# A change to a kernel

A Trainium2 kernel in raw Bass. Each change is traced through the code before it is run; then its result is given, and at the end why.

## The inputs

From the reference program:

~~~python
kernel_name = 'mk_perceiver_d1_seqx_r4_b1d950'
~~~

The reference program's inputs, by name, type and shape:

~~~text
x: float32 [64, 32, 256]
ctx_1024: float32 [64, 257, 256]
L0_xattn_Wq: float32 [256, 256]
L0_xattn_bq: float32 [256]
L0_xattn_Wk: float32 [256, 256]
L0_xattn_bk: float32 [256]
L0_xattn_Wv: float32 [256, 256]
L0_xattn_bv: float32 [256]
L0_xattn_Wo: float32 [256, 256]
L0_xattn_bo: float32 [256]
L0_attn_norm_w: float32 [256]
L0_attn_in_proj_w: float32 [256, 5152]
L0_attn_conv_w: float32 [3072, 4]
L0_attn_conv_b: float32 [3072]
L0_attn_dt_bias: float32 [32]
L0_attn_A_log: float32 [32]
L0_attn_D: float32 [32]
L0_attn_gate_norm_w: float32 [2048]
L0_attn_out_proj_w: float32 [2048, 256]
L0_ffn_W1: float32 [1024, 256]
L0_ffn_b1: float32 [1024]
L0_ffn_W2: float32 [256, 1024]
L0_ffn_b2: float32 [256]
~~~

## The kernel

This version passes the check below. Parts that the changes do not touch are left out, as marked.

~~~python
from contextlib import ExitStack
import numpy as np
import concourse.bass as bass
from concourse import mybir
F32 = mybir.dt.float32
BF16 = mybir.dt.bfloat16
F32R = mybir.dt.float32r
ALU = mybir.AluOpType
ACT = mybir.ActivationFunctionType
AX = mybir.AxisListType
ds = bass.ds
P = 128
B, L, D = 64, 32, 256
S = 257
NH, HD = 16, 16
T = B * L
NT = T // P
BT = P // L
DC = D // P
KC = 2
SW = S + 1
# ... lines 22 to 24 left out
MH, MP = 32, 64
MG, MN = 8, 64
HPG = MH // MG
TAPS = 4
D_IN = MH * MP
CONV = D_IN + 2 * MG * MN
D_PROJ = D_IN + CONV + MH
CH = D_IN // P
CB = MG * MN // P
CC = CONV // P
# ... lines 35 to 37 left out
LOG_FLOOR = -200.0
QSCALE = float(HD) ** -0.5
FH = 4 * D
FC = FH // P
QB = 127.0
Q_EPS = 1e-5
ROUND = 1.5 * 2.0 ** 23
PASSES = ((0, 0), (1, 0), (0, 1))
def high_part(eng, out, x):
    return eng.tensor_copy(out.bitcast(F32R), x)
def low_part(eng, out, x, high):
    return eng.tensor_tensor(out.bitcast(F32R), x, high, ALU.subtract)
def wait(eng, sem, value):
    if not (isinstance(value, int) and value <= 0):
        eng.wait_ge(sem, value)
class Shared:
    def __init__(self, nc, ctx):
        def sb(name, shape, dt=F32):
            return ctx.enter_context(nc.sbuf_tensor(name, shape, dt))
        self.ident = sb("ident", [P, P])
        self.later = sb("later", [P, P])
# ... lines 59 to 65 stand in the diff
        self.conv_w = sb("conv_w", [P, CC, TAPS])
        self.conv_b = sb("conv_b", [P, CC])
        self.dskip = sb("dskip", [P, CH])
        self.dt_b = sb("dt_b", [P, MH])
# ... lines 70 to 77 stand in the diff
    n = 0
# ... lines 79 to 83 left out
    def select(t, pattern, base, mult, op=ALU.is_ge, fill=0.0):
# ... lines 85 to 88 left out
    later = sh.later[:, :].rearrange("p (b s) -> p b s", b=BT)
# ... lines 90 to 107 left out
        self.eng, self.sem, self.per = eng, sem, per
    def begin(self, u, before=0):
# ... lines 110 to 113 left out
    def settled(self, back=0):
        self.eng.wait_ge(self.sem, self.base + self.n - back)
    def end(self):
        assert self.n == self.per, (self.n, self.per)
def query_phase(nc, a, sh, at):
    NL = 4
    TL = NT // NL
    with ExitStack() as ctx:
        def sb(name, shape, dt=F32):
            return ctx.enter_context(nc.sbuf_tensor(name, shape, dt))
        def sem(name):
            return ctx.enter_context(nc.semaphore(name))
# ... lines 126 to 137 left out
        bqs = sb("bqs", [P, DC])
# ... lines 139 to 141 left out
        w1 = sb("w1", [P, FC, D])
# ... lines 143 to 148 stand in the diff
        wscale = sb("wscale", [P, 2])
        wrecip = sb("wrecip", [P, 2])
        pW = [ctx.enter_context(nc.psum_tensor(f"q_pW{i}", [P, 1024], BF16)) for i in range(2)]
        pS = ctx.enter_context(nc.psum_tensor("q_pS", [P, 512], F32))
        pT = ctx.enter_context(nc.psum_tensor("q_pT", [P, 2, 512], F32))
        pQ = ctx.enter_context(nc.psum_tensor("q_pQ", [P, 2, 512], F32))
        pV = ctx.enter_context(nc.psum_tensor("q_pV", [P, 512], F32))
        made, made_dve, in_w, in_bo, in_tail, in_v = (
            sem(n) for n in ("made", "made_dve", "in_w", "in_bo", "in_tail", "in_v"))
        in_x = [sem(f"in_x{i}") for i in range(NL)]
        stats_ok, mv_ok, var_ok, std_ok, rstd_ok, xn_ok, xnT_ps, xnT_ok, q_ps, q_ok, x_ok = (
            sem(n) for n in ("stats_ok", "mv_ok", "var_ok", "std_ok", "rstd_ok", "xn_ok", "xnT_ps", "xnT_ok",
# ... lines 161 to 167 stand in the diff
        x_rows = a["x"].rearrange("(t b) l d -> (b l) t d", b=BT)
        with nc.Block() as block:
            @block.sync
            def _(sp):
                for i in range(NL):
                    sp.dma_start(sh.x[:, i * TL:(i + 1) * TL, :], x_rows[:, i * TL:(i + 1) * TL, :]
                                 ).then_inc(in_x[i], 16)
                sp.dma_start(wq[:], a["wq"].rearrange("(c p) n -> p c n", p=P)).then_inc(in_w, 16)
                sp.dma_start(bq[:], a["bq"].rearrange("(c p) -> p c", p=P), allow_slow_non_contiguous=True).then_inc(in_w, 16)
                sp.dma_start(bo[:], a["bo"].partition_broadcast(P)).then_inc(in_bo, 16)
                sp.dma_start(w1[:], a["w1"].rearrange("(j p) n -> p j n", p=P)).then_inc(in_ffn, 16)
                sp.dma_start(w2[:], a["w2"].rearrange("(c p) n -> p c n", p=P)).then_inc(in_ffn, 16)
                sp.dma_start(tail_rows[:], a["ctx"][:, S - 1, :]).then_inc(in_tail, 16)
                sp.dma_start(wk[:], a["wk"].rearrange("(c p) n -> p c n", p=P)).then_inc(in_v, 16)
                sp.dma_start(wv[:], a["wv"].rearrange("(c p) n -> p c n", p=P)).then_inc(in_v, 16)
                sp.dma_start(at.wo[:], a["wo"].rearrange("(c p) n -> p c n", p=P)).then_inc(in_v, 16)
                sp.dma_start(at.bk[:], a["bk"].rearrange("(c p) -> p c", p=P), allow_slow_non_contiguous=True).then_inc(in_v, 16)
# ... lines 185 to 191 stand in the diff
                pool.memset(ones[:, :], 1.0).then_inc(ones_ok, 1)
                pool.wait_ge(in_bo, 16)
                for i in range(NL):
                    pool.wait_ge(xn_ok, (i + 1) * TL)
# ... lines 196 to 201 stand in the diff
                act.activation(bqs[:], bq[:], ACT.Copy, scale=QSCALE).then_inc(bqs_ok, 1)
# ... lines 203 to 205 left out
                def tokens_t(t, b):
                    act.wait_ge(xnT_ps, t + 1)
                    act.activation(xnT[:, b], pT[:, b, 0:D].rearrange("p (c n) -> p c n", c=DC),
                                   ACT.Copy).then_inc(xnT_ok, 1)
# ... lines 210 to 217 stand in the diff
                        tokens_t(2 * i + b + 1, 1 - b)
# ... lines 219 to 223 left out
                act.activation(tailT[:], pV[:, 0:DC * B].rearrange("p (c b) -> p c b", c=DC),
                               ACT.Copy).then_inc(tailT_ok, 1)
# ... lines 226 to 234 stand in the diff
                for t in range(NT):
                    if t % TL == 0:
# ... lines 237 to 345 left out
class Attention:
# ... lines 347 to 353 stand in the diff
        self.bk = sb("bk", [P, DC])
        self.bv = sb("bv", [P, D])
        self.tailT = sb("tailT", [P, 2, DC, B])
        self.qmask = sb("qmask", [P, 8])
# ... lines 358 to 360 left out
def attention_phase(nc, a, sh, at):
    with ExitStack() as ctx:
        def sb(name, shape, dt=F32):
            return ctx.enter_context(nc.sbuf_tensor(name, shape, dt))
        def ps(name):
            return ctx.enter_context(nc.psum_tensor(name, [P, 512], F32))
        def sem(name):
            return ctx.enter_context(nc.semaphore(name))
        NBUF = 4
        rows = sb("ctx_rows", [P, NBUF, KC * D])
# ... lines 371 to 378 stand in the diff
        rinv = sb("rinv", [P, 2, NG])
# ... lines 380 to 385 left out
        pX = [ps(f"a_pX{i}") for i in range(3)]
        pS = [ps(f"a_pS{i}") for i in range(2)]
# ... lines 388 to 390 left out
        in_rows = [sem(f"in_rows{i}") for i in range(NBUF)]
        in_vtb = [sem(f"in_vtb{i}") for i in range(NBUF)]
# ... lines 393 to 399 stand in the diff
        stats_ok = sem("a_stats_ok")
        (qbd_ok, tailpv_ok, omr_ok) = (sem("a_" + n) for n in ("qbd_ok", "tailpv_ok", "omr_ok"))
# ... lines 402 to 412 left out
        with nc.Block() as block:
            @block.sync
            def _(sp):
                def load(k, i):
                    sp.dma_start(rows[:, i, :], ctx_rows[ds(k, 1), :, :].rearrange("a p n -> p (a n)")
                                 ).then_inc(in_rows[i], 16)
                    sp.dma_start(vtb[:, i, :], at.vtail_dram[ds(k, 1), :].rearrange("a n -> (a n)")
# ... lines 420 to 426 stand in the diff
                    sp.dma_start(sh.gate_w[:], a["gate_w"].rearrange("(j p) -> p j", p=P)).then_inc(sh.in_p, 16)
                    sp.dma_start(sh.conv_w[:], a["conv_w"].rearrange("(j p) k -> p j k", p=P)).then_inc(sh.in_p, 16)
# ... lines 429 to 435 left out
                with sp.Fori(1, B // NBUF) as t:
                    for i in range(NBUF):
                        sp.wait_ge(ctxT_ps, t * NBUF + i - NBUF + 1)
                        sp.wait_ge(tailpv_ok, t * NBUF + i - NBUF + 1)
                        load(t * NBUF + i, i)
# ... lines 441 to 452 stand in the diff
                             ).then_inc(low_ok, 1)
# ... lines 454 to 464 left out
                def step(k, j, t):
                    if not isinstance(k, int) or k > 0:
                        tail_and_mask(k - 1, (j - 1) % 2, (j - 1) % NBUF)
                    if not (isinstance(k, int) and k == B - 1):
# ... lines 469 to 482 stand in the diff
                    act.activation(ctx_in[:, i, :, :], pX[0][:, :].rearrange("p (c s) -> p c s", c=DC), ACT.Copy
                                   ).then_inc(ctxT_ok, 1)
                def step(k, j, t):
                    more = not (isinstance(k, int) and k == B - 1)
# ... lines 487 to 502 left out
            def _(dve):
# ... lines 504 to 550 left out
                def step(k, j, t):
# ... lines 552 to 578 left out
                    if j == 2 and (not isinstance(t, int) or t > 0):
# ... lines 580 to 585 stand in the diff
                def last():
# ... lines 587 to 599 left out
            def _(pe):
# ... lines 601 to 632 left out
                def scores(k, i, g):
                    if g == 0:
# ... lines 635 to 642 stand in the diff
                    for g in range(2):
# ... lines 644 to 666 left out
                def project(k):
                    pe.wait_ge(oT_ok, k + 1)
                    for c in range(DC):
                        ins = pe.matmul(pY[:, D:2 * D], oT[:, c, :], at.wo[:, c, :],
                                        start=(c == 0), stop=(c == DC - 1))
                    ins.then_inc(y_ps, 1)
                def step(k, j, t):
# ... lines 674 to 699 left out
                    if j == 1 and (not isinstance(t, int) or t > 0):
                        project(k - 2)
# ... lines 702 to 708 stand in the diff
                values(0, 0)
# ... lines 710 to 719 left out
def mamba_phase(nc, a, sh):
    NU = NT // 2
    W2 = 2 * P
    with ExitStack() as ctx:
        def sb(name, shape, dt=F32):
            return ctx.enter_context(nc.sbuf_tensor(name, shape, dt))
        def sem(name):
            return ctx.enter_context(nc.semaphore("m_" + name))
        norm_w, gate_w, conv_w, conv_b, dskip, dt_b, a_log = (
            sh.norm_w, sh.gate_w, sh.conv_w, sh.conv_b, sh.dskip, sh.dt_b, sh.a_log)
# ... lines 730 to 735 stand in the diff
        vv = sb("m_vv", [P, 2, NT])
# ... lines 737 to 744 stand in the diff
        dtr = sb("dtr", [P, 2, MH])
        dtz = sb("dtz", [P, 2, MH])
        dtz2 = sb("dtz2", [P, 2, MH])
# ... lines 748 to 762 stand in the diff
        gr = sb("gr", [P, 2, MG])
        xt = sb("xt", [P, 2, 2, W2])
# ... lines 765 to 767 left out
        pA = ctx.enter_context(nc.psum_tensor("m_pA", [P, 512], F32))
        pC = [ctx.enter_context(nc.psum_tensor(f"m_pC{i}", [P, 512], F32)) for i in range(2)]
        pZ = ctx.enter_context(nc.psum_tensor("m_pZ", [P, 512], F32))
        pM = ctx.enter_context(nc.psum_tensor("m_pM", [P, 1024], F32))
        pT = [ctx.enter_context(nc.psum_tensor(f"m_pT{i}", [P, 512], F32)) for i in range(2)]
# ... lines 773 to 779 stand in the diff
        (sd_ok, xrT_ok, dtu_ok, dec_e, tap0_ok, silu_ok, z_ok, xt_ok, sq_ok, gsd_ok) = (
            sem(n) for n in ("sd_ok", "xrT_ok", "dtu_ok", "dec_e", "tap0_ok", "silu_ok", "z_ok", "xt_ok",
                             "sq_ok", "gsd_ok"))
        (r_ok, dec_ok, wp_ok, gate_ok, s2_ok) = (sem(n) for n in ("r_ok", "dec_ok", "wp_ok", "gate_ok", "s2_ok"))
        (xrT_ps, dt_ps, m_ps, conv_ps, z_ps, g_ps, xt_ps, y_ps, ss_ps, o_ps) = (
            sem(n) for n in ("xrT_ps", "dt_ps", "m_ps", "conv_ps", "z_ps", "g_ps", "xt_ps", "y_ps", "ss_ps",
                             "o_ps"))
        FREE = 1
        NPAR = 7 + 1
# ... lines 789 to 795 stand in the diff
# ... lines 796 to 803 left out
        def passes(body):
            def run(eng):
                with eng.Fori(0, NU - 1) as u:
                    body(u, True)
# ... lines 808 to 813 stand in the diff
                pool.memset(onecol[:, :], 0.0).then_inc(one_ok, 1)
                pool.wait_ge(one_ok, 2)
# ... lines 816 to 821 stand in the diff
# ... lines 822 to 824 left out
                def gate(u, g):
                    pool.wait_ge(yadd_ok, FREE + 2 * (MG * u + g + 1))
                    pool.wait_ge(z_ok, FREE + MG * u + g + 1)
                    z = sz[:, 2 * g:2 * g + 2, :]
                    pool.tensor_tensor(z, gg[:, g % 2, :, :], z, ALU.mult).then_inc(gate_ok, 1)
                def pair_sum(u, g):
                    pool.wait_ge(sq_ok, MG * u + g + 1)
# ... lines 832 to 847 stand in the diff
                        pool.tensor_tensor(d, d, dt[:, q, :].unsqueeze(2).broadcast_to((P, MH, L)),
# ... lines 849 to 861 left out
# ... lines 862 to 867 stand in the diff
                def tap0(u, s):
                    act.wait_ge(conv_ps, NCP * u + s + 1)
                    if s == 0:
                        wait(act, g_ps, 2 * u)
                    if s == AHEAD:
                        act.wait_ge(yadd_ok, FREE + 2 * MG * u)
                    for i in range(2):
                        j = 2 * pair(s) + i
                        act.activation(conv_out(j), pC[s % 2][:, i * W2:(i + 1) * W2], ACT.Identity,
                                       bias=conv_b[:, j:j + 1], scale=conv_w[:, j, TAPS - 1:TAPS]
                                       ).then_inc(tap0_ok, 1)
# ... lines 879 to 889 left out
                def silu_z(u, g):
                    act.wait_ge(z_ps, MG * u + g + 1)
                    act.activation(sz[:, 2 * g:2 * g + 2, :].rearrange("p j n -> p (j n)"), pZ[:, :],
                                   ACT.Silu).then_inc(z_ok, 1)
# ... lines 894 to 901 stand in the diff
                def dec_exp(u, q):
                    act.wait_ge(m_ps, 2 * u + q + 1)
# ... lines 904 to 918 left out
                def body(u, more):
                    tap0(u, AHEAD)
                    dec_exp(u, 0)
# ... lines 922 to 930 stand in the diff
                    silu(u, AHEAD + 1)
# ... lines 932 to 960 left out
                    if more:
                        tap0(u + 1, 3)
# ... lines 963 to 970 stand in the diff
            @block.vector
            def _(dve):
                own_ = Chain(dve, own, OWN)
                ts, tt, stt = dve.tensor_scalar, dve.tensor_tensor, dve.scalar_tensor_tensor
# ... lines 975 to 981 stand in the diff
                own_(ts(vv[:, 0, :], mv[:, :, 1], LN_EPS, None, ALU.add))
# ... lines 983 to 1000 left out
                def norms(u):
                    for q in range(2):
                        own_(ts(h[:, q, :], sh.x[:, ds(2 * u + q, 1), :].rearrange("p a d -> p (a d)"),
# ... lines 1004 to 1013 stand in the diff
                            dt_b[:, :].unsqueeze(1).broadcast_to((P, 2, MH)), ALU.add))
                    own_.settled()
                    stt(dtn[:], dtx[:], -1.0, dtx[:], ALU.mult, ALU.min).then_inc(nabs_ok, 1)
                def dt_series(u):
# ... lines 1018 to 1040 left out
                    own_(ts(dtz[:], dtr[:], LOG_FLOOR, None, ALU.max))
# ... lines 1042 to 1052 stand in the diff
                        for i in range(2):
# ... lines 1054 to 1101 left out
                def body(u, more):
                    own_.begin(u, before=ahead)
                    taps(u, AHEAD)
                    taps(u, AHEAD + 1)
# ... lines 1106 to 1111 stand in the diff
                    group_weights(u, 0)
                    taps(u, AHEAD + 3)
                    group_weights(u, 1)
                    for k in range(4, MG):
# ... lines 1116 to 1123 stand in the diff
                    group_weights(u, 7)
# ... lines 1125 to 1166 left out
            def _(pe):
                pe.wait_ge(sh.in_w, 32)
                def project(out, col):
                    for c in range(DC):
                        ins = pe.matmul(out, sh.w_in[:, c, col:col + P], xrT[:, c, :],
                                        start=(c == 0), stop=(c == DC - 1))
                    return ins
# ... lines 1174 to 1197 stand in the diff
                        pe.wait_ge(silu_ok, NCP * u + AHEAD)
# ... lines 1199 to 1201 left out
                    tok = slice(q * P, (q + 1) * P)
# ... lines 1203 to 1255 left out
                def head_t(u):
                    pe.wait_ge(xr_ok, 2 * u + 2)
                    if not isinstance(u, int):
                        pe.wait_ge(gv_ok, FREE + u - 1)
# ... lines 1260 to 1273 stand in the diff
                    gate(u, 0)
                    decays(u, 0)
# ... lines 1276 to 1287 stand in the diff
                        gate(u, k - 1)
# ... lines 1289 to 1317 left out
                for s in range(AHEAD):
# ... lines 1319 to 1325 stand in the diff
        def sb(name, shape, dt=F32):
            return ctx.enter_context(nc.sbuf_tensor("f_" + name, shape, dt))
        def pt(name, shape, dt=F32):
# ... lines 1329 to 1334 stand in the diff
        var = sb("var", [P, NT])
# ... lines 1336 to 1345 left out
        xr2 = sb("xr2", [P, 2])
        xk2 = sb("xk2", [P, 2])
# ... lines 1348 to 1351 left out
        ge = sb("ge", [P, 2, FH])
        q2a = sb("q2a", [P, 2, FH])
        q2 = sb("q2", [P, 2, FH])
        q2T = sb("q2T", [P, FC, P], BF16)
        xb = sb("xb", [P, NT, D])
        y = sb("y", [P, 2, D])
        pT1 = pt("pT1", [P, 512])
# ... lines 1359 to 1375 stand in the diff
                    step(t, t % 2)
# ... lines 1377 to 1386 left out
        def exists(t):
            return not isinstance(t, int) or 0 <= t < NT
# ... lines 1389 to 1394 stand in the diff
                    if exists(t - 2):
                        sp.wait_ge(y_ok, t - 1)
                        sp.dma_start(out_rows[ds(t - 2, 1), :, :].rearrange("a p d -> p (a d)"), y[:, b, :]
                                     ).then_inc(stored[b], 16)
                steps(step)(sp)
                for b in range(2):
                    sp.wait_ge(stored[b], 16 * (NT // 2))
            @block.gpsimd
            def _(pool):
                pool.wait_ge(in_b2, 16)
                for i in range(4):
                    n = NT // 4
                    x = sh.x[:, i * n:(i + 1) * n, :]
                    pool.tensor_tensor(xb[:, i * n:(i + 1) * n, :], x, b2[:, :].unsqueeze(1).broadcast_to((P, n, D)),
                                       ALU.add).then_inc(xb_ok, 1)
            @block.scalar
            def _(act):
                act.wait_ge(var_ok, 1)
                act.activation(sd[:, :], var[:, :], ACT.Sqrt).then_inc(sd_ok, 1)
                def step(t, b):
                    if exists(t - 2):
                        act.wait_ge(q2T_ps, t - 1)
                        act.activation(q2T[:, :, :].rearrange("p j n -> p (j n)"), pT2[:, :], ACT.Copy,
# ... lines 1418 to 1433 stand in the diff
                ts, tt, stt = dve.tensor_scalar, dve.tensor_tensor, dve.scalar_tensor_tensor
# ... lines 1435 to 1455 left out
                own_ = Chain(dve, own, OWN)
# ... lines 1457 to 1467 stand in the diff
                            dve.wait_ge(in_b1, 16)
                        wait(dve, ge_ok, t - 1)
# ... lines 1470 to 1487 left out
                    if first:
                        if not second:
                            own_.settled()
                        wait(dve, q1T_ps, t + 2)
# ... lines 1492 to 1498 stand in the diff
                            dve.wait_ge(xb_ok, 4)
                        wait(dve, stored[b], 8 * (t - b) - 16)
# ... lines 1501 to 1506 stand in the diff
                def begin():
# ... lines 1508 to 1513 left out
            def _(pe):
                def step(t, b):
# ... lines 1516 to 1522 left out
                    if exists(t + 1):
                        pe.wait_ge(q1T_ok, t + 2)
                        wait(pe, h1_ok, t + 1)
# ... lines 1526 to 1532 stand in the diff
                        pe.wait_ge(q1_ok, t + 3)
                        wait(pe, q1T_ok, t + 2)
# ... lines 1535 to 1538 left out
                    if exists(t - 2):
# ... lines 1540 to 1548 stand in the diff
    "wq": "L0_xattn_Wq", "bq": "L0_xattn_bq", "wk": "L0_xattn_Wk", "bk": "L0_xattn_bk",
# ... lines 1550 to 1555 left out
def build(nc, a, upto=4):
    with ExitStack() as ctx:
        sh = Shared(nc, ctx)
# ... lines 1559 to 1579 left out
~~~

## The check

Each version is built for the chip and then run in the instruction-level simulator with its race detector on. The run must end, and the outputs must be finite and agree with the reference within bounds. A version can fail by a data race, a semaphore race, a deadlock, NaN or inf, wrong values, a read of memory that it has not written, or a refusal by the build. The simulator fills memory that was never written with NaN and refuses most reads of bytes that still belong to an earlier tile.

## Change 1, to the kernel above

~~~diff
--- before.py
+++ after.py
@@ -59,7 +59,7 @@
         self.causal = sb("causal", [P, P])
         self.upto = sb("upto", [P, L])
         self.x = sb("x_all", [P, NT, D])
-        self.w_in = sb("w_in", [P, DC, D_PROJ])
+        self.w_in = sb("w_in", [P, DC, D_PROJ - D_IN])
         self.w_out = sb("w_out", [P, CH, D])
         self.norm_w = sb("norm_w", [P, DC])
         self.gate_w = sb("gate_w", [P, CH])
@@ -70,8 +70,8 @@
         self.a_log = sb("a_log", [P, MH])
         self.in_w = ctx.enter_context(nc.semaphore("in_mixer_w"))
         self.in_p = ctx.enter_context(nc.semaphore("in_mixer_p"))
-        self.w1T = sb("w1T", [P, DC, FH], BF16)
-        self.w2T = sb("w2T", [P, FC, D], BF16)
+        self.w1T_dram = nc.dram_tensor("w1T_dram", (P, DC, FH), BF16).ap()
+        self.w2T_dram = nc.dram_tensor("w2T_dram", (P, FC, D), BF16).ap()
         self.wq = sb("ffn_wq", [P, 2])
         self.stats = sb("x_stats", [P, NT, 6])
 def const_masks(pool, sh, qmask, omask, made):
@@ -143,6 +143,8 @@
         w2 = sb("w2", [P, DC, FH])
         wrow = (w1[:, :, :].rearrange("p j n -> p (j n)"), w2[:, :, :].rearrange("p c n -> p (c n)"))
         tern = sb("tern", [P, 2, FC * D], BF16)
+        w1T = sb("w1T", [P, DC, FH], BF16)
+        w2T = sb("w2T", [P, FC, D], BF16)
         identb = sb("identb", [P, P], BF16)
         ones = sb("ones", [P, P])
         wsum = sb("wsum", [P, 2])
@@ -161,7 +163,7 @@
                              "q_ps", "q_ok", "x_ok"))
         tailT_ps, tailT_ok, vtail_ps, vtail_ok, out_v, bqs_ok = (
             sem(n) for n in ("tailT_ps", "tailT_ok", "vtail_ps", "vtail_ok", "out_v", "bqs_ok"))
-        high_ok, low_ok = sem("high_ok"), sem("low_ok")
+        high_ok, low_ok, qlow_ok, out_wT = (sem(n) for n in ("high_ok", "low_ok", "qlow_ok", "out_wT"))
         in_ffn, ones_ok, id_ok, wsum_ok, wsum_ps, setup, tern_ok, wT_ps, wT_ok = (
             sem(n) for n in ("in_ffn", "ones_ok", "id_ok", "wsum_ok", "wsum_ps", "setup", "tern_ok", "wT_ps",
                              "wT_ok"))
@@ -185,7 +187,11 @@
                 sp.dma_start(at.bv[:], a["bv"].partition_broadcast(P)).then_inc(in_v, 16)
                 sp.wait_ge(vtail_ok, 1)
                 sp.dma_start(at.vtail_dram, vtail[:]).then_inc(out_v, 16)
+                sp.wait_ge(wT_ok, 4)
+                sp.dma_start(sh.w1T_dram, w1T[:]).then_inc(out_wT, 16)
+                sp.dma_start(sh.w2T_dram, w2T[:]).then_inc(out_wT, 16)
                 sp.wait_ge(out_v, 16)
+                sp.wait_ge(out_wT, 32)
             @block.gpsimd
             def _(pool):
                 const_masks(pool, sh, at.qmask, at.omask, made)
@@ -196,6 +202,10 @@
                     x = sh.x[:, i * TL:(i + 1) * TL, :]
                     pool.tensor_tensor(x, x, bo[:, :].unsqueeze(1).broadcast_to((P, TL, D)), ALU.add
                                        ).then_inc(x_ok, 1)
+                for i in range(NL):
+                    pool.wait_ge(q_ok, 2 * DC * TL * (i + 1))
+                    tok = slice(i * TL * P, (i + 1) * TL * P)
+                    low_part(pool, at.qT[:, 1, :, tok], at.qT[:, 1, :, tok], at.qT[:, 0, :, tok]).then_inc(qlow_ok, 1)
             @block.scalar
             def _(act):
                 act.wait_ge(in_w, 32)
@@ -210,8 +220,9 @@
                 def query(t, b):
                     act.wait_ge(q_ps, t + 1)
                     for c in range(DC):
-                        act.activation(at.qT[:, c, ds(t * P, P)], pQ[:, b, c * P:(c + 1) * P], ACT.Identity,
-                                       bias=bqs[:, c:c + 1], scale=QSCALE).then_inc(q_ok, 1)
+                        for q in (at.qT[:, 0, c, ds(t * P, P)].bitcast(F32R), at.qT[:, 1, c, ds(t * P, P)]):
+                            act.activation(q, pQ[:, b, c * P:(c + 1) * P], ACT.Identity,
+                                           bias=bqs[:, c:c + 1], scale=QSCALE).then_inc(q_ok, 1)
                 tokens_t(0, 0)
                 with act.Fori(0, NT // 2 - 1) as i:
                     for b in range(2):
@@ -226,9 +237,9 @@
                 for i in range(4):
                     act.wait_ge(wT_ps, i + 1)
                     if i < 2:
-                        dst = sh.w1T[:, i, :]
+                        dst = w1T[:, i, :]
                     else:
-                        dst = sh.w2T[:, 4 * (i - 2):4 * (i - 1), :].rearrange("p j n -> p (j n)")
+                        dst = w2T[:, 4 * (i - 2):4 * (i - 1), :].rearrange("p j n -> p (j n)")
                     act.activation(dst, pW[i % 2][:, :], ACT.Copy).then_inc(wT_ok, 1)
             @block.vector
             def _(dve):
@@ -347,7 +358,7 @@
     def __init__(self, nc, ctx):
         def sb(name, shape, dt=F32):
             return ctx.enter_context(nc.sbuf_tensor(name, shape, dt))
-        self.qT = sb("qT", [P, DC, T])
+        self.qT = sb("qT", [P, 2, DC, T])
         self.wk = sb("wk", [P, 2, DC, D])
         self.wv = sb("wv", [P, 2, DC, D])
         self.wo = sb("wo", [P, DC, D])
@@ -371,8 +382,9 @@
         vtb = sb("vtb", [P, NBUF, D])
         ctx_in = sb("ctxT_in", [P, 2, DC, KC * P])
         ctxT = sb("ctxT", [P, 2, 2, DC, SW])
-        kT = sb("kT", [P, 2, DC, SW])
-        qbd = sb("qbd", [P, 2, DC, 8 * L])
+        k_in = sb("kT_in", [P, 2, DC, S])
+        kT = sb("kT", [P, 2, 2, DC, SW])
+        qbd = sb("qbd", [P, 2, 2, DC, 8 * L])
         prob = sb("prob", [P, 2, NG, SW])
         nmax = sb("nmax", [P, 2, NG])
         rsum = sb("rsum", [P, 2, NG])
@@ -393,7 +405,7 @@
         (ctxT_ps, k_ps, v_ps, s_ps, pT_ps, o_ps, oT_ps, y_ps) = (sem("a_" + n) for n in (
             "ctxT_ps", "k_ps", "v_ps", "s_ps", "pT_ps", "o_ps", "oT_ps", "y_ps"))
         (ctxT_ok, k_ok, p_ok) = (sem("a_" + n) for n in ("ctxT_ok", "k_ok", "p_ok"))
-        high_ok, low_ok, pad_ok = (sem("a_" + n) for n in ("high_ok", "low_ok", "pad_ok"))
+        high_ok, low_ok, klow_ok, pad_ok = (sem("a_" + n) for n in ("high_ok", "low_ok", "klow_ok", "pad_ok"))
         (tail_ok, v_ok, max_ok, pT_ok, rinv_ok, oadd_ok, onrm_ok, oT_ok, x1_ok) = (
             sem("a_" + n) for n in ("tail_ok", "v_ok", "max_ok", "pT_ok", "rinv_ok", "oadd_ok", "onrm_ok",
                                     "oT_ok", "x1_ok"))
@@ -420,7 +432,7 @@
                                  .partition_broadcast(P)).then_inc(in_vtb[i], 16)
                 for i in range(NBUF):
                     load(i, i)
-                sp.dma_start(sh.w_in[:], a["in_w"].rearrange("(c p) n -> p c n", p=P)).then_inc(sh.in_w, 16)
+                sp.dma_start(sh.w_in[:], a["in_w"].rearrange("(c p) n -> p c n", p=P)[:, :, D_IN:]).then_inc(sh.in_w, 16)
                 sp.dma_start(sh.w_out[:], a["out_w"].rearrange("(j p) n -> p j n", p=P)).then_inc(sh.in_w, 16)
                 with nc.allow_non_contiguous_dma(reason="a few small parameters"):
                     sp.dma_start(sh.norm_w[:], a["norm_w"].rearrange("(c p) -> p c", p=P)).then_inc(sh.in_p, 16)
@@ -441,12 +453,18 @@
             @block.gpsimd
             def _(pool):
                 def spread_q(k, i):
+                    for part in range(2):
+                        for c in range(DC):
+                            ins = pool.tensor_tensor(
+                                qbd[:, i, part, c, :].bitcast(F32R).rearrange("p (h l) -> p h l", h=8),
+                                at.qT[:, part, c, ds(k * L, L)].unsqueeze(1).broadcast_to((P, 8, L)),
+                                at.qmask[:, :].unsqueeze(2).broadcast_to((P, 8, L)), ALU.mult)
+                    ins.then_inc(qbd_ok, 1)
+                def keys_low(k, i):
                     for c in range(DC):
-                        ins = pool.tensor_tensor(
-                            qbd[:, i, c, :].rearrange("p (h l) -> p h l", h=8),
-                            at.qT[:, c, ds(k * L, L)].unsqueeze(1).broadcast_to((P, 8, L)),
-                            at.qmask[:, :].unsqueeze(2).broadcast_to((P, 8, L)), ALU.mult)
-                    ins.then_inc(qbd_ok, 1)
+                        pool.wait_ge(k_ok, 2 * k + c + 1)
+                        low_part(pool, kT[:, i, 1, c, 0:S], k_in[:, i, c, :], kT[:, i, 0, c, 0:S]
+                                 ).then_inc(klow_ok, 1)
                 def low(k, i):
                     pool.wait_ge(high_ok, k + 1)
                     low_part(pool, ctxT[:, i, 1, :, 0:KC * P], ctx_in[:, i, :, :], ctxT[:, i, 0, :, 0:KC * P]
@@ -469,14 +487,17 @@
                         low(k + 1, (j + 1) % 2)
                         pool.wait_ge(s_ps, 4 * k)
                         spread_q(k + 1, (j + 1) % 2)
+                        keys_low(k + 1, (j + 1) % 2)
                 low(0, 0)
                 spread_q(0, 0)
+                keys_low(0, 0)
                 steps(pool, step, lambda: tail_and_mask(B - 1, 1, NBUF - 1))
             @block.scalar
             def _(act):
                 def keys(k, i, c):
                     act.wait_ge(k_ps, 2 * k + c + 1)
-                    act.activation(kT[:, i, c, 0:S], pX[1 + c][:, 0:S], ACT.Identity,
+                    act.activation(k_in[:, i, c, :], pX[1 + c][:, 0:S], ACT.Identity, bias=at.bk[:, c:c + 1])
+                    act.activation(kT[:, i, 0, c, 0:S].bitcast(F32R), pX[1 + c][:, 0:S], ACT.Identity,
                                    bias=at.bk[:, c:c + 1]).then_inc(k_ok, 1)
                 def ctx_t(k, i):
                     act.wait_ge(ctxT_ps, k + 1)
@@ -580,6 +601,7 @@
                         statistics(t - 1)
                 for i in range(2):
                     dve.memset(ctxT[:, i, :, :, S:SW], 0.0).then_inc(pad_ok, 1)
+                    dve.memset(kT[:, i, :, :, S:SW], 0.0).then_inc(pad_ok, 1)
                 tail(0, 0)
                 high(0, 0)
                 values(0, 0)
@@ -635,8 +657,13 @@
                         pe.wait_ge(qbd_ok, k + 1)
                     pe.wait_ge(k_ok, 2 * k + g // 2 + 1)
                     wait(pe, p_ok, 4 * k + g - 1)
-                    pe.matmul(pS[g % 2][:, 0:S], qbd[:, i, g // 2, (g % 2) * P:(g % 2 + 1) * P],
-                              kT[:, i, g // 2, 0:S], start=True, stop=True).then_inc(s_ps, 1)
+                    for n, (qp, kp) in enumerate(PASSES):
+                        if kp == 1:
+                            pe.wait_ge(klow_ok, 2 * k + g // 2 + 1)
+                        ins = pe.matmul(pS[g % 2][:, 0:SW],
+                                        qbd[:, i, qp, g // 2, (g % 2) * P:(g % 2 + 1) * P].bitcast(F32R),
+                                        kT[:, i, kp, g // 2, :].bitcast(F32R), start=(n == 0), stop=(n == 2))
+                    ins.then_inc(s_ps, 1)
                 def prob_t(k, i, h):
                     pe.wait_ge(p_ok, 4 * k + 2 * h + 2)
                     wait(pe, pT_ok, 2 * k + h)
@@ -702,7 +729,7 @@
                     if not first:
                         pv(k - 1, p, (j - 1) % BT, 2)
                         pv(k - 1, p, (j - 1) % BT, 3)
-                pe.wait_ge(pad_ok, 2)
+                pe.wait_ge(pad_ok, 4)
                 ctx_t(0, 0, 0)
                 keys(0, 0, 0)
                 keys(0, 0, 1)
@@ -730,6 +757,7 @@
         a_over = sb("a_over", [P, MH])
         a_lo = sb("a_lo", [P, MH])
         a_hi = sb("a_hi", [P, MH])
+        wz = sb("wz", [P, 2, DC, D_IN])
         onecol = sb("onecol", [P, 2 * P])
         mv = sb("m_mv", [P, NT, 2])
         tmp = sb("m_tmp", [P, 2, NT])
@@ -737,8 +765,8 @@
         sd = sb("m_sd", [P, 2, NT])
         rs = sb("m_rs", [P, 2, NT])
         h = sb("m_h", [P, 2, D])
-        xr = sb("m_xr", [P, 2, D])
         xrT = sb("m_xrT", [P, DC, W2])
+        xrTs = sb("m_xrTs", [P, 2, DC, W2])
         dtx = sb("dtx", [P, 2, MH])
         dtn = sb("dtn", [P, 2, MH])
         dtu = sb("dtu", [P, 2, MH])
@@ -748,15 +776,14 @@
         dtp = sb("dtp", [P, 2, MH])
         dt = sb("dt", [P, 2, MH])
         la = sb("la", [P, 2, MH])
-        las = sb("las", [P, 2, 2, MH])
         r_ = sb("m_r", [P, 2, MH * L])
-        later = sb("m_later", [P, P])
         dec = sb("dec", [P, 2, MH * L])
         xc = sb("xc", [P, CH + CB, W2])
         cpre = sb("cpre", [P, CB, W2])
         cz = sb("cz", [P, CB, 2, W2])
         gm = sb("gm", [P, 2, MG * P])
         sz = sb("sz", [P, CH, W2])
+        wz_in = sz[:, :, :].rearrange("p (c j) n -> p c (j n)", c=DC)
         s2 = sb("s2", [P, 2, MG, P])
         gv = sb("gv", [P, 2, MG])
         gsd = sb("gsd", [P, 2, MG])
@@ -773,7 +800,8 @@
         pO = (pT[0][:, :], pT[1][:, :], pM[:, 0:512], pM[:, 512:1024])
         (one_ok, w_ok, a_split, a_own, aexp_ok, a_ok) = (
             sem(n) for n in ("one_ok", "w_ok", "a_split", "a_own", "aexp_ok", "a_ok"))
-        stats_ok, later_ok = sem("stats_ok"), sem("later_ok")
+        in_wz = [sem(f"in_wz{c}") for c in range(DC)]
+        stats_ok, wzh_ok, wzl_ok, xlow_ok = (sem(n) for n in ("stats_ok", "wzh_ok", "wzl_ok", "xlow_ok"))
         (own, vv_ok, xr_ok, nabs_ok, la_ok, taps_ok, gm_ok, wv_ok, yadd_ok, gv_ok, gr_ok, acc_ok) = (
             sem(n) for n in ("own", "vv_ok", "xr_ok", "nabs_ok", "la_ok", "taps_ok", "gm_ok", "wv_ok",
                              "yadd_ok", "gv_ok", "gr_ok", "acc_ok"))
@@ -789,7 +817,7 @@
         NCP = CC // 2
         AHEAD = 2 * CB // 2
         NS = MG // 2
-        OWN = 25 + (TAPS - 2) * CC
+        OWN = 23 + (TAPS - 2) * CC
         def pair(s):
             return MG + s if s < AHEAD else s - AHEAD
         def conv_out(j):
@@ -808,6 +836,10 @@
                 body(NU - 1, False)
             return run
         with nc.Block() as block:
+            @block.sync
+            def _(sp):
+                for c in range(DC):
+                    sp.dma_start(wz_in[:, c, :], a["in_w"][c * P:(c + 1) * P, 0:D_IN]).then_inc(in_wz[c], 16)
             @block.gpsimd
             def _(pool):
                 pool.memset(cz[:], 0.0).then_inc(one_ok, 1)
@@ -816,6 +848,9 @@
                 pool.memset(onecol[:, P - 1:P], 1.0).then_inc(one_ok, 1)
                 pool.wait_ge(sh.in_p, 16 * NPAR)
                 pool.wait_ge(sh.in_w, 32)
+                for c in range(DC):
+                    pool.wait_ge(wzh_ok, c + 1)
+                    low_part(pool, wz[:, 1, c, :], wz_in[:, c, :], wz[:, 0, c, :]).then_inc(wzl_ok, 1)
                 pool.tensor_tensor(sh.w_out[:], sh.w_out[:], gate_w[:, :].unsqueeze(2).broadcast_to((P, CH, D)),
                                    ALU.mult).then_inc(w_ok, 1)
                 def group_weights(u, g):
@@ -832,16 +867,15 @@
                     v = sq[:, g % 2, :, :].rearrange("p e (q n) -> p e q n", q=2)
                     pool.tensor_tensor(s2[:, :, g, :], v[:, 0, :, :], v[:, 1, :, :], ALU.add).then_inc(s2_ok, 1)
                 def body(u, more):
+                    pool.wait_ge(xrT_ok, 2 * DC * (u + 1))
+                    low_part(pool, xrTs[:, 1], xrT[:], xrTs[:, 0]).then_inc(xlow_ok, 1)
                     for q in range(2):
                         if q == 0:
                             pool.wait_ge(la_ok, u + 1)
-                        else:
-                            pool.wait_ge(m_ps, 2 * u + 1)
-                        for part in range(2):
-                            pool.tensor_tensor(r_[:, part, :].bitcast(F32R).rearrange("p (h t) -> p h t", h=MH),
-                                               las[:, part, q, :].unsqueeze(2).broadcast_to((P, MH, L)),
-                                               sh.upto[:, :].unsqueeze(1).broadcast_to((P, MH, L)),
-                                               ALU.mult).then_inc(r_ok, 1)
+                        pool.tensor_tensor(r_[:, q, :].rearrange("p (h t) -> p h t", h=MH),
+                                           la[:, q, :].unsqueeze(2).broadcast_to((P, MH, L)),
+                                           sh.upto[:, :].unsqueeze(1).broadcast_to((P, MH, L)),
+                                           ALU.mult).then_inc(r_ok, 1)
                     for q in range(2):
                         pool.wait_ge(dec_e, 2 * u + q + 1)
                         d = dec[:, q, :].rearrange("p (h t) -> p h t", h=MH)
@@ -862,6 +896,9 @@
             @block.scalar
             def _(act):
                 act.sem_inc(z_ok, FREE)
+                def gate_weights(c):
+                    act.wait_ge(in_wz[c], 16)
+                    act.activation(wz[:, 0, c, :].bitcast(F32R), wz_in[:, c, :], ACT.Copy).then_inc(wzh_ok, 1)
                 act.wait_ge(vv_ok, 1)
                 act.activation(sd[:], vv[:], ACT.Sqrt).then_inc(sd_ok, 1)
                 act.wait_ge(sh.in_p, 16 * NPAR)
@@ -894,8 +931,9 @@
                 def tokens_t(u):
                     act.wait_ge(xrT_ps, u + 1)
                     for c in range(DC):
-                        act.activation(xrT[:, c, :], pA[:, c * W2:(c + 1) * W2], ACT.Copy,
-                                       scale=norm_w[:, c:c + 1]).then_inc(xrT_ok, 1)
+                        for x in (xrT[:, c, :], xrTs[:, 0, c, :].bitcast(F32R)):
+                            act.activation(x, pA[:, c * W2:(c + 1) * W2], ACT.Copy,
+                                           scale=norm_w[:, c:c + 1]).then_inc(xrT_ok, 1)
                 def dt_exp(u):
                     act.wait_ge(nabs_ok, u + 1)
                     act.activation(dtu[:], dtn[:], ACT.Exp).then_inc(dtu_ok, 1)
@@ -922,9 +960,9 @@
                     tap0(u, AHEAD + 1)
                     dec_exp(u, 1)
                     silu_z(u, 0)
+                    tap0(u, AHEAD + 2)
                     for s in range(AHEAD):
                         silu(u, s)
-                    tap0(u, AHEAD + 2)
                     silu(u, AHEAD)
                     silu_z(u, 1)
                     tap0(u, AHEAD + 3)
@@ -963,8 +1001,10 @@
                 act.wait_ge(a_split, 4)
                 act.activation(a_lo[:, :], a_lo[:, :], ACT.Exp).then_inc(aexp_ok, 1)
                 act.activation(a_hi[:, :], a_hi[:, :], ACT.Exp).then_inc(aexp_ok, 1)
+                gate_weights(0)
                 tokens_t(0)
                 dt_exp(0)
+                gate_weights(1)
                 for s in range(AHEAD):
                     tap0(0, s)
                 passes(body)(act)
@@ -975,7 +1015,6 @@
                 for begun in (acc_ok, gv_ok, yadd_ok):
                     dve.sem_inc(begun, FREE)
                 own_.begin(0)
-                high_part(dve, later[:, :], sh.later[:, :]).then_inc(later_ok, 1)
                 for t in range(NT):
                     own_(dve.bn_aggr(mv[:, t, :], sh.stats[:, t, :]))
                 own_.settled()
@@ -1004,10 +1043,11 @@
                                 mv[:, ds(2 * u + q, 1), 0:1].rearrange("p a n -> p (a n)"),
                                 rs[:, 0, ds(2 * u + q, 1)], ALU.subtract, ALU.mult))
                     own_.settled()
-                    for q in range(2):
-                        ts(xr[:, q, :], h[:, q, :], rs[:, 1, ds(2 * u + q, 1)], None, ALU.mult).then_inc(xr_ok, 1)
                     x = sh.x[:, ds(2 * u, 2), :]
                     own_(tt(x, x, h[:], ALU.add))
+                    own_.settled()
+                    for q in range(2):
+                        ts(h[:, q, :], h[:, q, :], rs[:, 1, ds(2 * u + q, 1)], None, ALU.mult).then_inc(xr_ok, 1)
                 def dt_raw(u):
                     dve.wait_ge(dt_ps, u + 1)
                     own_(tt(dtx[:], pA[:, 0:W2].rearrange("p (q n) -> p q n", q=2)[:, :, P - MH:P],
@@ -1042,11 +1082,7 @@
                     own_.settled()
                     own_(tt(dtr[:], dtz[:], a_hi[:, :].unsqueeze(1).broadcast_to((P, 2, MH)), ALU.mult))
                     own_.settled()
-                    own_(ts(la[:], dtr[:], LOG_FLOOR, None, ALU.max))
-                    own_.settled()
-                    own_(high_part(dve, las[:, 0], la[:]))
-                    own_.settled()
-                    low_part(dve, las[:, 1], la[:], las[:, 0]).then_inc(la_ok, 1)
+                    ts(la[:], dtr[:], LOG_FLOOR, None, ALU.max).then_inc(la_ok, 1)
                 def taps(u, s):
                     dve.wait_ge(tap0_ok, CC * u + 2 * s + 2)
                     for k in range(1, TAPS):
@@ -1106,6 +1142,8 @@
                     if not (isinstance(u, int) and u == 0):
                         for q in range(2):
                             statistics(u - 1, q)
+                    if more:
+                        norms(u + 1)
                     taps(u, AHEAD + 2)
                     masked(u, 0)
                     masked(u, 1)
@@ -1116,8 +1154,6 @@
                         taps(u, AHEAD + k)
                         skip_add(u, k - 4)
                         group_weights(u, k - 2)
-                        if k == 6 and more:
-                            norms(u + 1)
                     skip_add(u, 4)
                     group_weights(u, 6)
                     skip_add(u, 5)
@@ -1174,24 +1210,29 @@
                 def conv(u, s):
                     wait(pe, taps_ok, CC * u + 2 * s - 2)
                     for i in range(2):
-                        ins = project(pC[s % 2][:, i * W2:(i + 1) * W2], D_IN + (2 * pair(s) + i) * P)
+                        ins = project(pC[s % 2][:, i * W2:(i + 1) * W2], (2 * pair(s) + i) * P)
                     ins.then_inc(conv_ps, 1)
                 def gate(u, g):
                     pe.wait_ge(z_ok, FREE + MG * u + g)
+                    if g == 0:
+                        pe.wait_ge(xlow_ok, u + 1)
                     for i in range(2):
-                        ins = project(pZ[:, i * W2:(i + 1) * W2], (2 * g + i) * P)
+                        col = (2 * g + i) * P
+                        for n, (wp, xp) in enumerate(PASSES):
+                            for c in range(DC):
+                                ins = pe.matmul(pZ[:, i * W2:(i + 1) * W2], wz[:, wp, c, col:col + P].bitcast(F32R),
+                                                xrTs[:, xp, c, :].bitcast(F32R),
+                                                start=(n == 0 and c == 0), stop=(n == 2 and c == DC - 1))
                     ins.then_inc(z_ps, 1)
                 def decays(u, q):
-                    pe.wait_ge(r_ok, 2 * (2 * u + q + 1))
+                    pe.wait_ge(r_ok, 2 * u + q + 1)
                     if q == 0:
                         pe.wait_ge(acc_ok, FREE + 2 * MG * u)
                     else:
                         pe.wait_ge(dec_e, 2 * u + 1)
                     for i in range(2):
-                        for part in range(2):
-                            ins = pe.matmul(pM[:, i * 512:(i + 1) * 512], later[:, :].bitcast(F32R),
-                                            r_[:, part, i * 512:(i + 1) * 512].bitcast(F32R),
-                                            start=(part == 0), stop=(part == 1))
+                        ins = pe.matmul(pM[:, i * 512:(i + 1) * 512], sh.later[:, :],
+                                        r_[:, q, i * 512:(i + 1) * 512], start=True, stop=True)
                     ins.then_inc(m_ps, 1)
                 def products(u, q):
                     if q == 0:
@@ -1260,14 +1301,14 @@
                     for c in range(DC):
                         for q in range(2):
                             ins = pe.transpose(pA[:, c * W2 + q * P:c * W2 + (q + 1) * P],
-                                               xr[:, q, c * P:(c + 1) * P], sh.ident[:])
+                                               h[:, q, c * P:(c + 1) * P], sh.ident[:])
                     ins.then_inc(xrT_ps, 1)
                 def head_dt(u):
-                    pe.wait_ge(xrT_ok, DC * (u + 1))
+                    pe.wait_ge(xrT_ok, 2 * DC * (u + 1))
                     for q in range(2):
                         for c in range(DC):
                             ins = pe.matmul(pA[:, q * P:(q + 1) * P], xrT[:, c, q * P:(q + 1) * P],
-                                            sh.w_in[:, c, D_PROJ - P:D_PROJ], start=(c == 0), stop=(c == DC - 1))
+                                            sh.w_in[:, c, -P:], start=(c == 0), stop=(c == DC - 1))
                     ins.then_inc(dt_ps, 1)
                 def body(u, more):
                     conv(u, AHEAD)
@@ -1276,12 +1317,12 @@
                     conv(u, AHEAD + 1)
                     decays(u, 1)
                     conv(u, AHEAD + 2)
+                    conv(u, AHEAD + 3)
                     gate(u, 1)
                     products(u, 0)
-                    conv(u, AHEAD + 3)
                     x_t(u, 0)
+                    gate(u, 2)
                     products(u, 1)
-                    gate(u, 2)
                     for k in range(4, MG):
                         conv(u, AHEAD + k)
                         x_t(u, k - 3)
@@ -1319,7 +1360,7 @@
                     conv(0, s)
                 pe.wait_ge(one_ok, 3)
                 pe.wait_ge(w_ok, 1)
-                pe.wait_ge(later_ok, 1)
+                pe.wait_ge(wzl_ok, DC)
                 passes(body)(pe)
 def ffn_phase(nc, a, sh):
     with ExitStack() as ctx:
@@ -1329,6 +1370,8 @@
             return ctx.enter_context(nc.psum_tensor("f_" + name, shape, dt))
         def sem(name):
             return ctx.enter_context(nc.semaphore("f_" + name))
+        w1T = sb("w1T", [P, DC, FH], BF16)
+        w2T = sb("w2T", [P, FC, D], BF16)
         b1 = sb("b1", [P, FH])
         b2 = sb("b2", [P, D])
         mv = sb("mv", [P, NT, 2])
@@ -1359,17 +1402,17 @@
         p1 = pt("p1", [P, 2 * 512])
         pT2 = pt("pT2", [P, 2 * 512])
         p2 = [pt(f"p2{i}", [P, 512]) for i in range(2)]
+        in_wT = sem("in_wT")
         in_b1, in_b2, mv_ok, var_ok, sd_ok, rstd_ok, hn_ok, am_ok, xb_ok, own = (
             sem(n) for n in ("in_b1", "in_b2", "mv_ok", "var_ok", "sd_ok", "rstd_ok", "hn_ok", "am_ok",
                              "xb_ok", "own"))
         q1_ok, q1T_ps, q1T_ok, h_ps, h1_ok, ge_ok, q2a_ok, q2_ok, q2T_ps, q2T_ok, y_ps, y_ok = (
             sem(n) for n in ("q1_ok", "q1T_ps", "q1T_ok", "h_ps", "h1_ok", "ge_ok", "q2a_ok", "q2_ok",
                              "q2T_ps", "q2T_ok", "y_ps", "y_ok"))
-        xk2_ok = sem("xk2_ok")
         stored = [sem(f"stored{i}") for i in range(2)]
         out_rows = a["out"].rearrange("(t b) l d -> t (b l) d", b=BT)
         FIRST, LAST = 3, NT - 4
-        OWN = 5
+        OWN = 6
         def steps(step):
             def run(eng, begin=None, after=None):
                 for t in range(-3, FIRST):
@@ -1389,6 +1432,8 @@
         with nc.Block() as block:
             @block.sync
             def _(sp):
+                sp.dma_start(w1T[:], sh.w1T_dram).then_inc(in_wT, 16)
+                sp.dma_start(w2T[:], sh.w2T_dram).then_inc(in_wT, 16)
                 sp.dma_start(b1[:], a["b1"].partition_broadcast(P)).then_inc(in_b1, 16)
                 sp.dma_start(b2[:], a["b2"].partition_broadcast(P)).then_inc(in_b2, 16)
                 def step(t, b):
@@ -1418,16 +1463,12 @@
                                        bias=-ROUND).then_inc(q2T_ok, 1)
                     if exists(t):
                         act.wait_ge(h1_ok, t + 1)
+                        wait(act, q2a_ok, t - 1)
                         act.activation(ge[:, b, :], h1[:, b, :], ACT.Gelu).then_inc(ge_ok, 1)
                     if exists(t + 2):
                         act.wait_ge(q1T_ps, t + 3)
                         act.activation(q1T[:, :, :].rearrange("p c n -> p (c n)"), pT1[:, 0:D], ACT.Copy,
                                        bias=-ROUND).then_inc(q1T_ok, 1)
-                    if exists(t - 1):
-                        act.wait_ge(xk2_ok, t)
-                        wait(act, q2_ok, t - 2)
-                        act.activation(q2a[:, 1 - b, :], ge[:, 1 - b, :], ACT.Copy, bias=ROUND,
-                                       scale=xk2[:, 1 - b:2 - b]).then_inc(q2a_ok, 1)
                 steps(step)(act)
             @block.vector
             def _(dve):
@@ -1457,11 +1498,6 @@
                 def step(t, b):
                     if not isinstance(t, int):
                         own_.begin(t - FIRST, before=ahead[0])
-                    if exists(t - 2):
-                        dve.wait_ge(q2a_ok, t - 1)
-                        wait(dve, q2T_ps, t - 3)
-                        ts(q2[:, b, :], q2a[:, b, :], ROUND + QB, ROUND - QB - 1.0, ALU.min, ALU.max
-                           ).then_inc(q2_ok, 1)
                     if exists(t):
                         dve.wait_ge(h_ps, t + 1)
                         if isinstance(t, int) and t == 0:
@@ -1492,7 +1528,10 @@
                         ts(q1[:, 1 - b, :], hq, -QB - 1.0, ROUND, ALU.max, ALU.add).then_inc(q1_ok, 1)
                     if second:
                         own_.settled(back=1)
-                        ts(xk2[:, m], xr2[:, m], QB, None, ALU.mult).then_inc(xk2_ok, 1)
+                        own_(ts(xk2[:, m], xr2[:, m], QB, None, ALU.mult))
+                        own_.settled()
+                        ts(q2a[:, 1 - b, :], ge[:, 1 - b, :], xk2[:, m], QB, ALU.mult, ALU.min
+                           ).then_inc(q2a_ok, 1)
                     if exists(t - 2):
                         dve.wait_ge(y_ps, t - 1)
                         if isinstance(t, int) and t == 2:
@@ -1501,6 +1540,11 @@
                         stt(y[:, b, :], p2[b][:, 0:D], so2[:, b:b + 1],
                             xb[:, ds(t - 2, 1), :].rearrange("p a d -> p (a d)"), ALU.mult, ALU.add
                             ).then_inc(y_ok, 1)
+                    if second:
+                        dve.wait_ge(q2a_ok, t)
+                        wait(dve, q2T_ps, t - 2)
+                        ts(q2[:, 1 - b, :], q2a[:, 1 - b, :], -QB - 1.0, ROUND, ALU.max, ALU.add
+                           ).then_inc(q2_ok, 1)
                     if not isinstance(t, int):
                         own_.end()
                 ahead = [0]
@@ -1526,7 +1570,7 @@
                         for i in range(2):
                             for c in range(DC):
                                 ins = pe.matmul(p1[:, i * 512:(i + 1) * 512], q1T[:, c, :],
-                                                sh.w1T[:, c, i * 512:(i + 1) * 512],
+                                                w1T[:, c, i * 512:(i + 1) * 512],
                                                 start=(c == 0), stop=(c == DC - 1))
                         ins.then_inc(h_ps, 1)
                     if exists(t + 2):
@@ -1540,9 +1584,10 @@
                         pe.wait_ge(q2T_ok, t - 1)
                         wait(pe, y_ok, t - 3)
                         for j in range(FC):
-                            ins = pe.matmul(p2[b][:, 0:D], q2T[:, j, :], sh.w2T[:, j, :],
+                            ins = pe.matmul(p2[b][:, 0:D], q2T[:, j, :], w2T[:, j, :],
                                             start=(j == 0), stop=(j == FC - 1))
                         ins.then_inc(y_ps, 1)
+                pe.wait_ge(in_wT, 32)
                 steps(step)(pe)
 NAMES = {
     "x": "x", "ctx": "ctx_1024",
~~~

### Trace

1. Diff in order.
   - Shared: `w_in` loses D_IN columns; `w1T`/`w2T` go to DRAM.
   - Query: local `w1T`, `w2T`; sem `out_wT`; `qT` gets a high and a raw copy from ScalarE, and `low_part` on GpSimd.
   - Attention: `k_in`, split `kT` and `qbd`; `klow_ok`; `pad_ok` 4; three-pass scores.
   - Mamba: `wz` split, `wz_in` aliased on `sz`; `xrTs`; in-place `h`; fp32 `r_`; `la` replaces `las`; OWN 23; conv/gate/tap0 moves; `norms` earlier.
   - FFN: weights loaded from DRAM; `q2a` and `q2` on VectorE; OWN 6.

2. DRAM weights. SP waits `wT_ok` 4 (i = 0..3, one increment each), stores both tensors and waits `out_wT` 32 before the block ends. The FFN block loads them, and PE has `pe.wait_ge(in_wT, 32)` before its steps. The 32 is the full count of two DMAs, so the data has landed. Closed.

3. Is `q_ok` doubled under an old wait? ScalarE now adds 2*DC = 4 per tile, and GpSimd waits 2*2*4*(i+1) = 16, 32, 48, 64; the total is 16*4 = 64. The PE lines of this phase are left out, so a PE wait on `q_ok` might be weakened. The printed order on ScalarE is `tokens_t(2i+b+1)`, then presumably `query(2i+b)`. A matmul for tile t needs `xnT(t)`, which ScalarE writes after `query(t-2)`, the earlier reader of `pQ[b]`. ScalarE is strict FIFO by the Trainium skill's PSUM page, so that order covers the bank. The printed lines show no race.

4. Attention scores. The pads are two memsets for each of two slots, four increments, matching `pad_ok` 4. The columns are 0:258, inside a 512-float bank; columns 0..256 come from the keys and 257 from the memset. `keys_low` adds 2 per k; PE for k=0, g=2 waits `klow_ok` 2, and for k=5, g=0 it waits 11. Both match. The high half is written with an F32R output by ScalarE, the low half by `low_part`.

5. May `kT` or `k_in` be overwritten early? GpSimd in step k waits `s_ps` 4k, so all scores of k-1 are done, and then writes slot (k+1)%2 of `qbd` and `kT[...,1]`. ScalarE writes `k_in` for k+1 after `k_ps`, which PE raises after `scores(k-1)` under the old `kT` double buffering; those scores waited `klow_ok` for k-1, so the pool reads are finished. Could the new `k_ok` wait in GpSimd deadlock? It needs PE keys of k+1, which need `low(k+1)`, issued just above. The tail for k comes only in the next pool step, and PE in step k works on `pv(k - 1, ...)`. No cycle appears.

6. `wz_in` is a view of `sz`: 16*256 = 2*2048 floats, exact. SP fills it, ScalarE copies each c after `in_wz[c]` 16, and GpSimd subtracts after `wzh_ok`. `silu_z(0,0)` overwrites `sz` only after `z_ps` of `gate(0,0)`, and PE first has `pe.wait_ge(wzl_ok, DC)`. The reuse is ordered. GpSimd waits on `gate_weights(1)` while ScalarE waits `xrT_ps` and `dtu` inputs; these come from PE and VectorE before the PE wait on `wzl_ok`. ScalarE also waits `a_split` 4 before `gate_weights(0)`. Its producer is left out; the pool lines printed up to there contain none.

7. `w_in` columns. Convolution columns lose D_IN; the gate uses `wz`; dt uses `-P:`, which is 2976:3104, with the last 32 being dt. The contents match. Negative slicing is ordinary indexing, though the Trainium skill does not say how the builder treats it.

8. `xrTs`. `xrT_ok` rises 4 per u; GpSimd and `head_dt` wait 4(u+1): 4, 8, ..., 32. `gate(u,0)` waits `xlow_ok` u+1. ScalarE overwrites for u+1 only after `xrT_ps`, and the gates of u already read the old `xrT` under that order; they imply the low part of u finished. Can the new gate wait hang? Previously `decays(u,0)` and `dec_exp(u,0)` already required GpSimd to enter body(u) before ScalarE reached `silu_z(u,0)`, so no producer needed by body(u-1) can lie beyond this gate. Closed.

9. `h` in place. The sum `x + h` is followed by `own_.settled()` before the scaled write. Does `norms(u+1)` overwrite `h` before its transpose? `dt_raw(u)` waited `dt_ps` u+1; PE raises that after `head_t(u)` through `xrT_ok`. The wait precedes body(u), so the earlier placement is covered. OWN drops by `la` max and `high_part`, two: 25 to 23.

10. `r_` and `la`. Both q halves are written after `la_ok`; `r_ok` is 2u+q+1. The old readers finished because GpSimd waited `dec_e` of u-1 for both q. `la` takes the place of `las` at the same end of the dt series, and the pool reads now end earlier.

11. Moved convolutions, AHEAD = 4. `conv(u,6)` waits `taps_ok` CC*u+10 (pairs through 4), `conv(u,7)` waits +12 (through 5); VectorE does 4 and 5 first. ScalarE's `tap0` 6 needs `conv_ps` 7, given before `gate(u,1)`. `silu_z(u,1)` needs `gate(u,1)`, which needs `silu_z(u,0)`, already ahead of `tap0` 6. `gate(u,2)` before `products(u,1)` needs only `silu_z(u,1)`. No cycle.

12. FFN. At step t, `q2a` of t-1 uses settled `xk2`; one more own instruction gives 6. `ge[b]` is rewritten after `q2a_ok` t-1, the read of t-2. `q2` of t-1 waits `q2T_ps` t-2, the transpose of t-3 in that slot. First t=1: wait -1 is skipped. Min QB, then max -QB-1 plus ROUND keeps the old clamp.

13. Space in mamba, in bytes per partition. Shared is 60,528. Printed mamba tensors: `wz` 32,768, `xc` 20,480, `sz` 16,384, five of 8,192 (`r_`, `dec`, `cz`, `gm`, `s2`), four of 4,096 with `xrTs` (`cpre`, `xt` and a further small set among them), the rest small: about 131,520 in all. The sum is near 192,050 against about 212,800, leaving about 20,800 for three omitted lines; `gg` and `sq` take 8,192 and group weights plausibly 8,192 more. It appears to fit, with thin margin. The attention phase is smaller.

14. The riskiest new access is ScalarE's `silu_z` over `wz_in`, closed by the PE wait on `wzl_ok`. The remaining risks are the omitted space lines and any PE wait on `q_ok` in the omitted lines. The forecast is that the version passes.

Verdict before the run: it passes the check (chance of passing: 77 in 100).

### Result

The version passed the check.

## Why change 1 passed

A near version failed with a semaphore race:

~~~text
SemaphoreRace: Activation (I-3156) waits for semaphore $184 m_in_wz >= 16, which can be met by SP (I-2932) (incremented it to 16) and also by SP (I-2933) (incremented it to 32): on hardware the wait may pass after either.
~~~

From that version to this one:

~~~diff
--- before.py
+++ after.py
@@ -801,5 +801,5 @@
         (one_ok, w_ok, a_split, a_own, aexp_ok, a_ok) = (
             sem(n) for n in ("one_ok", "w_ok", "a_split", "a_own", "aexp_ok", "a_ok"))
-        in_wz = sem("in_wz")
+        in_wz = [sem(f"in_wz{c}") for c in range(DC)]
         stats_ok, wzh_ok, wzl_ok, xlow_ok = (sem(n) for n in ("stats_ok", "wzh_ok", "wzl_ok", "xlow_ok"))
         (own, vv_ok, xr_ok, nabs_ok, la_ok, taps_ok, gm_ok, wv_ok, yadd_ok, gv_ok, gr_ok, acc_ok) = (
@@ -840,5 +840,5 @@
             def _(sp):
                 for c in range(DC):
-                    sp.dma_start(wz_in[:, c, :], a["in_w"][c * P:(c + 1) * P, 0:D_IN]).then_inc(in_wz, 16)
+                    sp.dma_start(wz_in[:, c, :], a["in_w"][c * P:(c + 1) * P, 0:D_IN]).then_inc(in_wz[c], 16)
             @block.gpsimd
             def _(pool):
@@ -898,5 +898,5 @@
                 act.sem_inc(z_ok, FREE)
                 def gate_weights(c):
-                    act.wait_ge(in_wz, 16 * (c + 1))
+                    act.wait_ge(in_wz[c], 16)
                     act.activation(wz[:, 0, c, :].bitcast(F32R), wz_in[:, c, :], ACT.Copy).then_inc(wzh_ok, 1)
                 act.wait_ge(vv_ok, 1)
~~~

The easiest place to break is the new pair of loads. SP issues `sp.dma_start(wz_in[:, c, :], ...)` for c = 0 and c = 1 with no wait between them, and ScalarE reads each half separately. The lines that keep this right are `in_wz = [sem(f"in_wz{c}") for c in range(DC)]`, `.then_inc(in_wz[c], 16)` and `act.wait_ge(in_wz[c], 16)`. Only one DMA can meet each wait.

The near version used one `in_wz` and `16 * (c + 1)`. Its message names the Activation wait for `m_in_wz >= 16`, met by SP I-2932 or I-2933. That threshold is the c = 0 wait. The rule comes from the message, and the Trainium skill's page "DMA: Bandwidth & Descriptors" gives the chip reason: the 16 increments of a DMA come from engines that finish independently, so two DMAs in flight on one semaphore can reach 16 before the first has landed. ScalarE could then convert stale columns.

The later reuse of `sz` is ordered too. `pe.wait_ge(wzl_ok, DC)` stands before `passes(body)(pe)`, so `gate(0,0)`, and hence the first `silu_z` write, follows both reads of `wz_in`. Chip behaviour: not run.

The trace in hindsight. The forecast was right. Step 6 carried it: it matched each copy to "`in_wz[c]` 16" and ordered the reuse of `sz`. It did not say why two semaphores are needed, and step 14 names only the `silu_z` overwrite as riskiest. Recounted: `q_ok` ends at 64, `w_in` has 3104 columns, shared space is 60,528 bytes, and the constant term of OWN falls by two to 23. Steps 3, 5, 6 and 13 rest partly on left-out lines: the query order, the timing of `k_ps`, the producer of `a_split`, and three tensor lines. The pass settles the space doubt and the `q_ok` doubt for the simulator.

To carry over. When a change loads pieces of a buffer with several DMAs in flight and consumes each piece separately, check that every partial wait has a semaphore that no other DMA increments, unless that increment is ordered after the wait or after the increments that the wait counts.
